# A change to a kernel

A Trainium2 kernel in Tile. Each change is traced through the code before it is run; then its result is given, and at the end why.

## The inputs

From the reference program:

~~~python
kernel_name = 'mk_adaln_d1_jaxref_r4_48d38d'
~~~

The reference program's inputs, by name, type and shape:

~~~text
L0_attn_x: float32 [4, 1024, 256]
L0_attn_w_qkv: float32 [768, 256]
L0_attn_b_qkv: float32 [768]
L0_attn_w_o: float32 [256, 256]
L0_attn_b_o: float32 [256]
L0_ffn_gate_weight: float32 [32, 256]
L0_ffn_e_score_correction_bias: float32 [32]
L0_ffn_experts_gate_up: float32 [32, 256, 256]
L0_ffn_experts_down: float32 [32, 256, 128]
L0_ffn_shared_gate_w: float32 [256, 256]
L0_ffn_shared_up_w: float32 [256, 256]
L0_ffn_shared_down_w: float32 [256, 256]
L0_c: float32 [4, 256]
L0_wmod: float32 [256, 1536]
~~~

## The kernel

This version passes the check below. Parts that the changes do not touch are left out, as marked.

~~~python
from contextlib import ExitStack
import concourse.bass as bass
import concourse.tile as tile
from concourse import mybir
from concourse.masks import make_identity
from concourse._compat import with_exitstack
F32 = mybir.dt.float32
I32 = mybir.dt.int32
AF = mybir.ActivationFunctionType
ALU = mybir.AluOpType
AX = mybir.AxisListType
P = 128
B, S, D = 4, 1024, 256
H, HD = 16, 16
NG = H // 4
VD = HD + 1
VW = H * VD + 15
VW += VW % 2
NT = B * S // P
TB = S // P
KK = D // P
E, I, TOP_K, N_GROUP, TOPK_GROUP = 32, 128, 6, 8, 4
GS = E // N_GROUP
GROUPS = ((0, 1, 2), (3,))
ROUTE_SCALE = 2.5
EPS = 1e-5
NBLK = [-(-(len(bs) * S * TOP_K + E * (P - 1)) // (4 * P)) * 4 for bs in GROUPS]
XW = D + 16
ASIDE = (max(NBLK) + 1) * P
LOWEST = -3.0e38
TAKEN = 3.0e38
# ... lines 32 to 53 left out
):
    nc = tc.nc
    const = ctx.enter_context(tc.tile_pool(name="const", bufs=1))
    psum = ExitStack()
    ps1 = psum.enter_context(tc.tile_pool(name="ps1", bufs=7, space=bass.MemoryType.PSUM))
    ps2 = psum.enter_context(tc.tile_pool(name="ps2", bufs=1, space=bass.MemoryType.PSUM))
    def bank(name):
        return ps1.tile([P, 512], F32, tag="bank", name=name)
    x_sb = const.tile([P, NT, D], F32, name="x_sb")
# ... lines 63 to 65 left out
    ident = const.tile([P, P], F32, name="ident")
    make_identity(nc, ident)
    nhalf = const.tile([P, TB], F32, name="nhalf")
    nc.gpsimd.memset(nhalf, -0.5)
    sa = const.tile([P, KK, B], F32, name="sa")
    ca1 = const.tile([P, KK, B], F32, name="ca1")
    dram = ctx.enter_context(tc.tile_pool(name="dram", bufs=2, space=bass.MemoryType.DRAM))
    mod_rows = dram.tile([B, 4, D], F32, name="mod_rows", bufs=1)
    def run(*steps):
        steps = list(steps)
        while steps:
            for s in list(steps):
                if next(s, s) is s:
                    steps.remove(s)
    def chain(*parts):
        for p in parts:
            yield from p
    lnp = ctx.enter_context(tc.tile_pool(name="lnp", bufs=2))
    fr1 = ctx.enter_context(tc.tile_pool(name="fr1", bufs=1))
    fr2 = ctx.enter_context(tc.tile_pool(name="fr2", bufs=2))
    fr3 = ctx.enter_context(tc.tile_pool(name="fr3", bufs=3))
    fr4 = ctx.enter_context(tc.tile_pool(name="fr4", bufs=B))
    proj = ExitStack()
    prp = proj.enter_context(tc.tile_pool(name="prp", bufs=1, side="right"))
    wq_sb = prp.tile([P, KK, D], F32, name="wq_sb")
    wk_sb = prp.tile([P, KK, D], F32, name="wk_sb")
    wv_sb = prp.tile([P, KK, VW], F32, name="wv_sb")
    bq_sb = prp.tile([P, KK], F32, name="bq_sb")
    bk_sb = prp.tile([P, KK], F32, name="bk_sb")
    bv_sb = prp.tile([P, VW], F32, name="bv_sb")
    attn = ExitStack()
    wp = attn.enter_context(tc.tile_pool(name="wp", bufs=1))
    wo_sb = wp.tile([P, KK, D], F32, name="wo_sb")
    bo_sb = wp.tile([P, D], F32, name="bo_sb")
    with tc.tile_pool(name="setup", bufs=1) as sp:
        cT_sb = sp.tile([P, KK, B], F32, name="cT_sb")
        wmod_sb = sp.tile([P, KK, 6 * D], F32, name="wmod_sb")
# ... lines 103 to 114 left out
        sc = sp.tile([P, KK, B], F32, name="sc")
# ... lines 116 to 132 left out
        rows = sp.tile([B, 4, D], F32, name="rows")
        for half in range(2):
# ... lines 135 to 145 left out
        for part in (0, 3):
            row = rows[:, part, :]
            sgn = sp.tile([B, D], F32, name=f"sgn_{part}", tag="sgn")
            nc.vector.tensor_scalar(sgn, row, 0.0, 2.0, ALU.is_ge, ALU.mult)
            neg = sp.tile([B, D], F32, name=f"neg_{part}", tag="neg")
# ... lines 151 to 154 left out
    def statistics_steps(t0, n, name, res):
        st = lnp.tile([P, TB, 6], F32, name=f"st_{name}_{t0}", tag="st")
        mv = lnp.tile([P, TB, 2], F32, name=f"mv_{name}_{t0}", tag="mv")
        for t in range(n):
            nc.vector.bn_stats(st[:, t, :], x_sb[:, t0 + t, :])
            nc.vector.bn_aggr(mv[:, t, :], st[:, t, :])
            if t % 2:
                yield
        ve = lnp.tile([P, TB], F32, name=f"ve_{name}_{t0}", tag="ve")
        rstd = lnp.tile([P, TB], F32, name=f"rstd_{name}_{t0}", tag="rstd")
        nc.vector.tensor_scalar(ve[:, :n], mv[:, :n, 1], EPS, None, ALU.add)
        nc.gpsimd.tensor_tensor(rstd[:, :n], ve[:, :n], nhalf[:, :n], ALU.pow)
        res[:] = mv, rstd
    def layernorm_T(b, scale1, shift, dst):
        res = []
        yield from statistics_steps(b * TB, TB, "a", res)
        mv, rstd = res
        yield
        for half in range(2):
            xn = fr2.tile([P, 4, D], F32, name=f"xn_{b}_{half}", tag="turn")
# ... lines 175 to 193 left out
    gate_sb = fr1.tile([P, KK, E], F32, name="gate_sb")
    eb_sb = fr1.tile([P, E], F32, name="eb_sb")
    nc.scalar.dma_start(out=gate_sb, in_=gateT)
    nc.scalar.dma_start(out=eb_sb, in_=ebias.partition_broadcast(P))
    ones = fr1.tile([P, P], F32, name="ones")
    nc.gpsimd.memset(ones, 1.0)
    before = fr1.tile([P, P], F32, name="before")
    nc.gpsimd.affine_select(
        before, ones, pattern=[[1, P]], compare_op=ALU.is_gt, fill=0.0, base=0,
        channel_multiplier=-1,
    )
    upto = fr1.tile([P, P], F32, name="upto")
# ... lines 206 to 209 left out
    going = fr1.tile([P, E * TB], F32, name="going")
    nc.gpsimd.memset(going, 1.0)
    nc.gpsimd.memset(going.rearrange("p (e t) -> p e t", t=TB)[:, :, 0:1], 0.0)
    thresholds = fr1.tile([E, NT], F32, name="thresholds")
    own = fr1.tile([P, max(NBLK)], F32, name="own")
    slots = fr1.tile([P, TOP_K], F32, name="slots")
    sources = fr1.tile([P, NT], F32, name="sources")
# ... lines 217 to 220 left out
    for t, pattern, first, mult in (
        (own, [[P, max(NBLK)]], 1, 1), (slots, [[1, TOP_K]], 0, 0),
        (sources, [[P * TOP_K, NT]], ASIDE, TOP_K),
    ):
# ... lines 225 to 228 left out
    xds = [
        dram.tile([n * P, XW], F32, name=f"xd_{i}", bufs=1) for i, n in enumerate(NBLK)
    ]
    yds = [
        dram.tile([ASIDE + len(bs) * S * TOP_K, D], F32, name=f"yd_{i}", bufs=1)
# ... lines 234 to 236 left out
    def after(instruction, names):
        for name in names:
            tc.add_manual_dep(
                instruction.ins, name,
                mybir.DependencyInfo(mybir.DependencyClass.Sync, mybir.DependencyReason.DATA),
                reason="order",
            )
    def clear_steps():
        zero = prp.tile([P, XW], F32, name="zero")
        nc.gpsimd.memset(zero, 0.0)
        for xd, n in zip(xds, NBLK):
            rows = xd.rearrange("(n r p) d -> n p r d", p=P, r=8)
            for i in range(n // 8):
                clear = nc.scalar.dma_start(
                    out=rows[i], in_=zero.unsqueeze(1).to_broadcast([P, 8, XW])
                )
                after(clear, paces[-1:])
                yield
    h2s, h2ds, chosens, combs, ranks, carries, counts, bases, placed = ({} for _ in range(9))
    places, weights, numbers, scatters, backs = ({} for _ in range(5))
    def temp(b, slot, a, c):
        t = fr1.tile([P, TB * (E + 8)], F32, name=f"temp_{b}_{slot}", tag=f"temp{slot}")
        return t[:, : a * c].rearrange("p (a c) -> p a c", c=c)
    def small(name, *shape, dtype=F32):
        return fr1.tile(list(shape), dtype, name=name, tag=name.rsplit("_", 1)[0])
    def front_steps(b):
        mods = small(f"mods_{b}", P, 2, D)
        nc.sync.dma_start(out=mods, in_=mod_rows[b, 1:3, :].partition_broadcast(P))
        res = []
        h2 = h2s[b] = fr2.tile([P, TB, XW], F32, name=f"h2_{b}", tag="h2")
        h2d = h2ds[b] = dram.tile([S, D], F32, name=f"h2d_{b}", bufs=1)
        logits = temp(b, 0, TB, E)
        eng = nc.gpsimd if b + 1 < B else nc.vector
        for half in range(2):
            t0 = half * 4
            yield from statistics_steps(b * TB + t0, 4, "f", res)
            mv, rstd = res
            yield
            for t in range(4):
                h = h2[:, t0 + t, :D]
                nc.vector.tensor_scalar(
                    h, x_sb[:, b * TB + t0 + t, :], mv[:, t, 0:1], rstd[:, t : t + 1],
                    ALU.subtract, ALU.mult,
                )
                eng.tensor_mul(h, h, mods[:, 1, :])
                eng.tensor_add(h, h, mods[:, 0, :])
                yield
            for _ in range(2):
                yield
            nc.sync.dma_start(
                out=h2d[t0 * P : (t0 + 4) * P, :].rearrange("(t p) d -> p t d", p=P),
                in_=h2[:, t0 : t0 + 4, :D],
            )
            h2T = fr2.tile([P, KK, 512], F32, name=f"h2T_{b}_{half}", tag="turn")
            for kk in range(KK):
                pt = bank(f"pt2_{b}_{half}_{kk}")
                for i in range(4):
                    nc.tensor.transpose(
                        pt[:, i * P : (i + 1) * P], h2[:, t0 + i, kk * P : (kk + 1) * P], ident
                    )
                nc.scalar.copy(h2T[:, kk, :], pt)
                yield
            for i in range(0, 4, 2):
# ... lines 300 to 307 left out
                nc.vector.tensor_copy(
                    logits[:, t0 + i : t0 + i + 2, :],
                    pl[:, : 2 * E].rearrange("p (t e) -> p t e", e=E),
                )
                yield
        score = temp(b, 1, TB, E)
        nc.scalar.activation(score, logits, AF.Sigmoid)
        yield
        sfc = temp(b, 2, TB, E)
        nc.vector.tensor_add(sfc, score, eb_sb.unsqueeze(1).to_broadcast([P, TB, E]))
        gsc = small(f"gsc_{b}", P, TB, N_GROUP + 4)
        nc.gpsimd.memset(gsc, LOWEST)
# ... lines 320 to 357 left out
        chosen = chosens[b] = fr3.tile([P, E, TB], F32, name=f"chosen_{b}", tag="chosen")
        chosen_t = chosen.rearrange("p e t -> p t e")
        nc.vector.tensor_scalar(chosen_t, mrep[:, :, :E], TAKEN, None, ALU.is_ge)
        comb = combs[b] = fr3.tile([P, TB, E], F32, name=f"comb_{b}", tag="comb")
# ... lines 362 to 383 left out
        rank = ranks[b] = fr3.tile([P, E, TB], F32, name=f"rank_{b}", tag="rank")
# ... lines 385 to 397 left out
        carry = carries[b] = fr3.tile([P, E], F32, name=f"carry_{b}", tag="carry")
        count = counts[b] = fr3.tile([E, 1], F32, name=f"count_{b}", tag="count")
        if first:
            nc.vector.tensor_copy(carry, pc[:, :E])
            nc.vector.tensor_copy(count, pc[:E, E : E + 1])
        else:
            nc.vector.tensor_add(carry, carries[b - 1], pc[:, :E])
            nc.vector.tensor_add(count, counts[b - 1], pc[:E, E : E + 1])
        yield
    def base_steps(gi):
        bs, nblk = GROUPS[gi], NBLK[gi]
        nt = len(bs) * TB
        above = small(f"above_{gi}", E, NT)[:, :nt]
        nc.vector.tensor_scalar(above, thresholds[:, :nt], counts[bs[-1]], None, ALU.is_lt)
        need = small(f"need_{gi}", E, P)
        nc.vector.tensor_reduce(need[:, 0:1], above, AX.X, ALU.add)
        nc.vector.tensor_scalar(need, ones[:E, :], need[:, 0:1], None, ALU.mult)
        yield
        pb = bank(f"pb_{gi}")
        nc.tensor.matmul(pb[:, :E], need, before[:E, :E], start=True, stop=True)
        nc.tensor.matmul(pb[:E, E : E + 1], upto[:E, :E], need[:, 0:1], start=True, stop=True)
        base = bases[gi] = small(f"base_{gi}", P, E)
        nc.vector.tensor_scalar(base, pb[:, :E], float(P), 1.0, ALU.mult, ALU.add)
        end = small(f"end_{gi}", E, 1)
        nc.vector.tensor_scalar(end, pb[:E, E : E + 1], float(P), None, ALU.mult)
        past = small(f"past_{gi}", E, max(NBLK))[:, :nblk]
        nc.vector.tensor_scalar(past, own[:E, :nblk], end, None, ALU.is_ge)
        yield
        pe = bank(f"pe_{gi}")
        nc.tensor.matmul(pe[0:1, :nblk], ones[:E, 0:1], past, start=True, stop=True)
        number = numbers[gi] = fr1.tile([1, nblk], I32, name=f"number_{gi}")
        nc.vector.tensor_scalar(
            number, pe[0:1, :nblk], float(E - 1), float(2 * I), ALU.min, ALU.mult
        )
        yield
    def place_steps(gi, bs):
        for b in bs:
            place = temp(b, 1, E, TB)
            nc.vector.tensor_add(
                place, ranks[b], bases[gi].unsqueeze(2).to_broadcast([P, E, TB])
            )
            nc.vector.tensor_mul(place, place, chosens[b])
            p8 = placed[b] = fr4.tile([P, TB, 8], F32, name=f"p8_{b}", tag="p8")
            yield
            for t in range(TB):
                nc.vector.max(p8[:, t, :], place[:, :, t])
                if t % 4 == 3:
                    yield
            pi = places[b] = fr4.tile([P, TB, 8], I32, name=f"pi_{b}", tag="pi")
            nc.vector.tensor_scalar(pi, p8, -1.0, 0.0, ALU.add, ALU.max)
            wk = weights[b] = fr4.tile([P, TB, 8], F32, name=f"wk_{b}", tag="wk")
            for k in range(TOP_K):
                is_k = temp(b, 2, TB, E)
                nc.vector.tensor_tensor(
                    is_k, place.rearrange("p e t -> p t e"),
                    p8[:, :, k : k + 1].to_broadcast([P, TB, E]), ALU.is_equal,
                )
                nc.vector.tensor_mul(is_k, is_k, combs[b])
                nc.vector.tensor_reduce(wk[:, :, k], is_k, AX.X, ALU.add)
                yield
    def scatter_steps(gi):
        scatters[gi] = []
        first = GROUPS[gi][0]
        order = GROUPS[gi][::-1]
        for n, b in enumerate(order):
            h2 = h2s[b]
            nc.gpsimd.memset(h2[:, :, D + 8 :], 0.0)
            nc.gpsimd.tensor_copy(h2[:, :, D : D + 8], placed[b])
            t0 = (b - first) * TB
            nc.gpsimd.tensor_copy(h2[:, :, D + 8], sources[:, t0 : t0 + TB])
            for t in range(TB):
                if t == 4 and n == 1:
                    c = order[2]
                    h2s[c] = fr2.tile([P, TB, XW], F32, name=f"h2_again_{c}", tag="h2")
                    nc.gpsimd.dma_start(
                        out=h2s[c][:, :, :D], in_=h2ds[c].rearrange("(t p) d -> p t d", p=P)
                    )
                for k in range(TOP_K):
                    i = nc.gpsimd.indirect_dma_start(
                        out=xds[gi][:, :],
                        out_offset=bass.IndirectOffsetOnAxis(
                            ap=places[b][:, t, k : k + 1], axis=0
                        ),
                        in_=h2s[b][:, t, :], in_offset=None,
                    )
                    scatters[gi].append(i.ins.name)
                    tc.declare_no_dep(i.ins, group=f"scatter_{gi}", reason="rows of their own")
                    tc.add_to_no_dep_group(f"scatter_{gi}", i.ins)
                    after(i, paces[-1:])
                    yield
    ap1 = attn.enter_context(tc.tile_pool(name="ap1", bufs=1))
    ap2 = attn.enter_context(tc.tile_pool(name="ap2", bufs=2))
    ap3 = attn.enter_context(tc.tile_pool(name="ap3", bufs=3))
    qTs, kTs, mxs = [], [], []
    for i in range(3):
        qTs.append(wp.tile([P, S], F32, name=f"qT_{i}"))
        kTs.append(wp.tile([P, S], F32, name=f"kT_{i}"))
        nc.gpsimd.memset(kTs[i], 1.0)
    for i in range(2):
        mxs.append(wp.tile([P, TB, P], F32, name=f"mx_{i}"))
        nc.gpsimd.memset(mxs[i], 0.0)
    NU = B * NG
    NQ = 4 * TB
    hT, v_sb, qcs, kcs, parts, pTs, pos, ovs, ocs, rds, gas = ({} for _ in range(11))
    def hT_steps(b):
        hT[b] = prp.tile([P, KK, S], F32, name=f"hT_{b}", tag="hT")
        yield from layernorm_T(b, ca1, sa, hT[b])
    def v_step(b, i):
        t, cols = i // 2, slice(i % 2 * VW // 2, (i % 2 + 1) * VW // 2)
        if i == 0:
            v_sb[b] = ap2.tile([P, TB, VW], F32, name=f"v_{b}", tag="v")
        pv = bank(f"pv_{b}_{i}")
        for kk in range(KK):
            nc.tensor.matmul(
                pv[:, : VW // 2], hT[b][:, kk, t * P : (t + 1) * P], wv_sb[:, kk, cols],
                start=(kk == 0), stop=(kk == KK - 1),
            )
        nc.vector.tensor_add(v_sb[b][:, t, cols], pv[:, : VW // 2], bv_sb[:, cols])
    def project(n, i):
        b, hg = divmod(n, NG)
        ch = hg // 2
        if i == 0:
            qcs[n] = prp.tile([P, S], F32, name=f"qc_{n}", tag="qc")
            kcs[n] = prp.tile([P, S], F32, name=f"kc_{n}", tag="kc")
        w, cols = (wq_sb, wk_sb)[i // 4], slice(i % 4 * 256, (i % 4 + 1) * 256)
        pq = bank(f"pq_{n}_{i}")
        for kk in range(KK):
# ... lines 525 to 539 left out
    def spread(n):
        nc.gpsimd.memset(qTs[n % 3], 0.0)
        for src, dst in ((qcs[n - n % 2], qTs[n % 3]), (kcs[n - n % 2], kTs[n % 3])):
            for g in range(4):
                r0 = (n % 2 * 4 + g) * HD
                nc.sync.dma_start(out=dst[32 * g : 32 * g + HD, :], in_=src[r0 : r0 + HD, :])
    def maxima(n, m):
        if m == 0:
            parts[n] = ap2.tile([P, 2, TB, 4], F32, name=f"part_{n}", tag="part")
        i, half, pr = m // 4, m // 2 % 2, m % 2
# ... lines 550 to 558 left out
    def take_off_maxima(n, half):
        mx, part, qT = mxs[n % 2], parts[n], qTs[n % 3]
        tiles = slice(4 * half, 4 * half + 4)
        nc.vector.tensor_max(
            mx[:, tiles, :].rearrange("p i (g r) -> p i g r", r=32)[:, :, :, HD],
            part[:, 0, tiles, :], part[:, 1, tiles, :],
        )
        pmx = bank(f"pmx_{n}_{half}")
        for i in range(4):
            nc.tensor.transpose(pmx[:, i * P : (i + 1) * P], mx[:, half * 4 + i, :], ident)
        cols = slice(half * 512, (half + 1) * 512)
        nc.vector.tensor_sub(qT[:, cols], qT[:, cols], pmx)
    def exponentials(n, m):
        half, kc, pr = m // 16, m // 2 % TB, 1 - m % 2
        if m % 2 == 0:
            pTs[n, half, kc] = ap3.tile([P, 4, 512], F32, name=f"pT_{n}_{half}_{kc}", tag="pT")
# ... lines 575 to 584 left out
    def values(n, half, kc):
        b, hg = divmod(n, NG)
        if kc == 0:
            pos[n, half] = ps2.tile([P, 512], F32, name=f"po_{n}_{half}", tag="po")
        for g in range(4):
            v0 = (hg * 4 + g) * VD
            nc.tensor.matmul(
                pos[n, half][32 * g : 32 * g + 32, :],
                v_sb[b][:, kc, v0 : v0 + 32], pTs[n, half, kc][:, g, :],
                start=(kc == 0), stop=(kc == TB - 1),
            )
    def take_values(n, half):
        if half == 0:
            ovs[n] = ap2.tile([P, 2, 512], F32, name=f"ov_{n}", tag="ov")
        nc.vector.tensor_copy(ovs[n][:, half, :], pos[n, half])
    def gather(n):
        b = n // NG
        if n % NG == 0:
            gas[b] = ap2.tile([P, D], F32, name=f"ga_{b}", tag="ga")
            nc.sync.dma_start(out=gas[b], in_=mod_rows[b, 0, :].partition_broadcast(P))
        sums = ap2.tile([64, 64], F32, name=f"sums_{n}", tag="sums")
# ... lines 606 to 613 left out
        od = dram.tile([2, 8, HD, 4, 64], F32, name=f"od_{n}", tag="od")
# ... lines 615 to 619 left out
        ocs[n] = ap2.tile([P, 2, 4, 64], F32, name=f"oc_{n}", tag="oc")
# ... lines 621 to 625 left out
        inv = dram.tile([2, 8, 4, 64], F32, name=f"inv_{n}", tag="inv")
        nc.sync.dma_start(out=inv.rearrange("k r g a -> (k r g) a"), in_=sums)
        rds[n] = ap1.tile([P, 2, 4, 64], F32, name=f"rd_{n}", tag="rd")
# ... lines 629 to 633 left out
    def beside(n):
        return nc.gpsimd if n < NU - 4 else nc.vector
    def normalize(n):
        beside(n).tensor_mul(
            ocs[n].rearrange("p k g a -> p (k g a)"), ocs[n].rearrange("p k g a -> p (k g a)"),
            rds[n].rearrange("p k g a -> p (k g a)"),
        )
    def project_out(n, i):
# ... lines 642 to 650 left out
        tmp = ap2.tile([P, D], F32, name=f"tmp_{n}_{i}", tag="tmp")
        nc.vector.tensor_add(tmp, pp[:, :D], bo_sb)
        xs = x_sb[:, b * TB + 2 * hg + i, :]
        beside(n).tensor_mul(tmp, tmp, gas[b])
        beside(n).tensor_add(xs, xs, tmp)
    regs = [nc.tensor.alloc_register(f"expert_{i}") for i in range(4)]
    gbs = {}
    def load_gb(b):
        if b not in gbs:
            gbs[b] = f2.tile([P, D], F32, name=f"gb_{b}", tag="gb")
            nc.sync.dma_start(out=gbs[b], in_=mod_rows[b, 3, :].partition_broadcast(P))
        return gbs[b]
    def four_tiles(name, src, queue):
        xg = fr2.tile([P, 4, XW], F32, name=f"xg_{name}", tag="turn")
        return xg, queue.dma_start(out=xg[:, :, : src.shape[2]], in_=src)
    def turned(name, xg):
        pt = bank(f"px_{name}").rearrange("p (k j r) -> p k j r", k=KK, j=2)
        for j in range(2):
            for kk in range(KK):
                nc.tensor.transpose(pt[:, kk, j, :], xg[:, j, kk * P : (kk + 1) * P], ident)
        xT = f2.tile([P, KK, 2, P], F32, name=f"xT_{name}", tag="xT")
        nc.scalar.copy(xT, pt)
        return xT
    def shared_steps(b, last=False):
        gb = load_gb(b)
        hv = h2ds[b].rearrange("(n j p) d -> n p j d", p=P, j=4)
        xg, xT = {}, {}
        def turn(n):
            if n == 2:
                xg[1] = four_tiles(f"sh_{b}_{n}", hv[1], nc.scalar)[0]
            xT[n] = turned(f"sh_{b}_{n}", xg[n // 2][:, n % 2 * 2 : n % 2 * 2 + 2, :D])
        xg[0] = four_tiles(f"sh_{b}_0", hv[0], nc.sync if b == 0 else nc.scalar)[0]
        if b == 0:
            yield
        turn(0)
        for n in range(4):
            acts = []
            if n < 3:
                turn(n + 1)
            for s in range(2):
                gu = bank(f"gu_{b}_{n}_{s}").rearrange("p (j r) -> p j r", j=2)
                for j in range(2):
                    for kk in range(KK):
                        nc.tensor.matmul(
                            gu[:, j, :], sw1[:, s, kk, j * I : (j + 1) * I],
                            xT[n][:, kk, :, :].rearrange("p j r -> p (j r)"),
                            start=(kk == 0), stop=(kk == KK - 1),
                        )
                sg = f2.tile([P, 256], F32, name=f"ssg_{b}_{n}_{s}", tag="sg")
                paces.append(nc.scalar.activation(sg, gu[:, 0, :], AF.Silu).ins.name)
                a = f2.tile([P, 256], F32, name=f"sa_{b}_{n}_{s}", tag=("a", "aT")[s])
                nc.vector.tensor_mul(a, sg, gu[:, 1, :])
                acts.append(a)
                yield
            pn = bank(f"pn_{b}_{n}")
            for j in range(2):
                for s in range(2):
                    nc.tensor.matmul(
                        pn[:, j * D : (j + 1) * D], acts[s][:, j * P : (j + 1) * P],
                        sw2[:, s, :], start=(s == 0), stop=(s == 1),
                    )
            t = b * TB + n * 2
            so = f3.tile([P, 2, D], F32, name=f"so_{b}_{n}", tag="y")
            nc.vector.tensor_mul(
                so, pn.rearrange("p (j d) -> p j d", d=D),
                gb.unsqueeze(1).to_broadcast([P, 2, D]),
            )
            nc.vector.tensor_add(x_sb[:, t : t + 2, :], x_sb[:, t : t + 2, :], so)
            if last:
                nc.sync.dma_start(out=out_v[:, t : t + 2, :], in_=x_sb[:, t : t + 2, :])
            yield
    def expert_steps(gi):
        xv = xds[gi].rearrange("(n j p) d -> n p j d", p=P, j=4)
        backs[gi] = []
        n_pairs = NBLK[gi] // 2
        xg, xT, aT, ex, to = {}, {}, {}, {}, {}
        def load(m):
            xg[m], ins = four_tiles(f"{gi}_{m}", xv[m], nc.sync)
            assert len(scatters[gi]) == len(GROUPS[gi]) * TB * TOP_K
            after(ins, scatters[gi])
        def address(m, turned_back):
            slot = f6.tile([P, 4, TOP_K], F32, name=f"slot_{gi}_{m}", tag="slot")
            i = nc.vector.tensor_tensor(
                slot, xg[m][:, :, D : D + TOP_K],
                own[:, 4 * m : 4 * m + 4].unsqueeze(2).to_broadcast([P, 4, TOP_K]),
                ALU.is_equal,
            )
            after(i, turned_back)
            nc.vector.tensor_mul(slot, slot, slots.unsqueeze(1).to_broadcast([P, 4, TOP_K]))
            number = f6.tile([P, 4], F32, name=f"slotn_{gi}_{m}", tag="slotn")
            nc.vector.tensor_reduce(number, slot, AX.X, ALU.add)
            nc.vector.tensor_add(number, number, xg[m][:, :, D + 8])
            to[m] = f6.tile([P, 4], I32, name=f"to_{gi}_{m}", tag="to")
            nc.vector.tensor_max(to[m], number, own[:, 4 * m : 4 * m + 4])
        def turn(n):
            xT[n] = turned(f"{gi}_{n}", xg[n // 2][:, n % 2 * 2 : n % 2 * 2 + 2, :D])
        def up(n):
            ex[n] = []
            for j in range(2):
                reg = regs[2 * (n % 2) + j]
                nc.tensor.reg_load(reg, numbers[gi][0:1, 2 * n + j : 2 * n + j + 1])
                ex[n].append(nc.tensor.snap(reg, min_val=0, max_val=(E - 1) * 2 * I))
            pg = bank(f"pg_{gi}_{n}").rearrange("p (j i) -> p j i", j=2)
            for j in range(2):
# ... lines 755 to 760 left out
            sg = f2.tile([P, 2, I], F32, name=f"sg_{gi}_{n}", tag="sg")
            paces.append(nc.scalar.activation(sg, pg[:, :, :I], AF.Silu).ins.name)
            a = f2.tile([P, 2, I], F32, name=f"a_{gi}_{n}", tag="a")
            nc.vector.tensor_mul(a, sg, pg[:, :, I:])
            return a
        def turn_back(n, a):
            pt = bank(f"pa_{gi}_{n}")
            for j in range(2):
                nc.tensor.transpose(pt[:, j * P : (j + 1) * P], a[:, j, :], ident)
            aT[n] = f2.tile([P, 2, P], F32, name=f"aT_{gi}_{n}", tag="aT")
            return nc.vector.tensor_copy(
                aT[n], pt[:, : 2 * P].rearrange("p (j r) -> p j r", j=2)
            )
        def down(n):
# ... lines 775 to 780 left out
            y = f3.tile([P, 2, D], F32, name=f"y_{gi}_{n}", tag="y")
# ... lines 782 to 799 left out
        for n in range(n_pairs + 1):
# ... lines 801 to 805 left out
            if n < n_pairs:
                i = turn_back(n, a)
            if n % 2 and n + 1 < n_pairs:
                address(n // 2 + 1, [i.ins.name])
                if n + 5 < n_pairs:
# ... lines 811 to 814 left out
    def combine_steps(gi, stores):
        nonlocal n_ring
        assert len(backs[gi]) == NBLK[gi]
        yv = yds[gi][ASIDE:, :].rearrange("(t p k) d -> t p k d", p=P, k=TOP_K)
        summed = []
        def finish(t, acc, store):
            nc.vector.tensor_add(x_sb[:, t, :], x_sb[:, t, :], acc)
            if store:
                nc.sync.dma_start(out=out_v[:, t, :], in_=x_sb[:, t, :])
        for n, b in enumerate(GROUPS[gi]):
            gb = load_gb(b)
            for t in range(TB):
                yks = []
                for i in range(0, TOP_K, 2):
                    yks.append(ring[n_ring % len(ring)])
                    n_ring += 1
                    load = nc.sync.dma_start(out=yks[-1], in_=yv[n * TB + t, :, i : i + 2, :])
                    after(load, backs[gi])
                    after(load, paces[-1:])
                acc = yks[0][:, 0, :]
                nc.scalar.activation(acc, acc, AF.Identity, scale=weights[b][:, t, 0:1])
                for k in range(1, TOP_K):
                    nc.vector.scalar_tensor_tensor(
                        acc, yks[k // 2][:, k % 2, :], weights[b][:, t, k : k + 1], acc,
                        ALU.mult, ALU.add,
                    )
                nc.gpsimd.tensor_mul(acc, acc, gb)
                summed.append((b * TB + t, acc, b in stores))
                if len(summed) > 1:
                    finish(*summed.pop(0))
                yield
        finish(*summed.pop(0))
    jobs = {}
    def at(quad, fn, *args):
        jobs.setdefault(quad, []).append(lambda: fn(*args))
    for b in range(B):
        q = NQ * NG * b
        if b > 0:
            steps = hT_steps(b)
            for k in (10, 11, 12, 13, 14, 15, 16, 17, 25, 26, 27, 29, 31):
                at(q - 3 * NQ + k, lambda s=steps: next(s, None))
            for i in range(8):
                at(q - (2 - i // 4) * NQ + 3 + 2 * (i % 4), project, NG * b, i)
            for i in range(16):
                at(q - (2 - i // 6) * NQ + 11 + 2 * (i % 6) + (i % 6 > 3) * 6, v_step, b, i)
            at(q - NQ + 12, spread, NG * b)
        else:
            for i in range(16):
                at(2 * i + 1, v_step, 0, i)
        for i in range(8):
            at(q + (i // 4) * NQ + 3 + 2 * (i % 4), project, NG * b + 2, i)
# ... lines 866 to 868 left out
    for n in range(NU):
        q = NQ * n
        at(q + 19, take_off_maxima, n, 0)
        at(q + NQ + 1, take_off_maxima, n, 1)
        at(q + NQ + 18, take_values, n, 0)
        last = q + 2 * NQ + 2
        at(last, take_values, n, 1)
        at(last, gather, n)
        if n < NU - 1:
            at(last + 9, normalize, n)
            for i in range(2):
                at(last + 21 + 2 * i, project_out, n, i)
    clear = clear_steps()
    for k in range(sum(NBLK) // 8):
        at(NQ + 8 + 8 * k, lambda: next(clear, None))
    fronts = {b: front_steps(b) for b in range(B)}
    def both(*steps):
        steps = list(steps)
        while steps:
            for s in list(steps):
                if next(s, s) is s:
                    steps.remove(s)
            yield
    routing = chain(fronts[2], base_steps(0), place_steps(0, (2,)))
    placing = place_steps(0, (1, 0))
    scattering = scatter_steps(0)
    for b in range(2):
        for k in range(4 * NQ):
            at(NQ * (NG * b + 5) + 25 + k, lambda s=fronts[b]: next(s, None))
    def third(k):
        if next(routing, routing) is routing:
            next(placing, None)
            for _ in range(2 if k % 7 == 0 else 1):
                next(scattering, None)
        else:
            next(routing, None)
    n_quads = NQ * (NU + 1) + 3
    for k in range(n_quads - NQ * (NG * 2 + 5) - 25):
        at(NQ * (NG * 2 + 5) + 25 + k, third, k)
    for k in range(14):
        at(NQ * NU + 2 + 2 * k, lambda: next(fronts[3], None))
    def switch():
        nonlocal fp, f2, f3, f6, sw1, sw2
        proj.close()
        fp, f2, f3, f6 = (
            ctx.enter_context(
                tc.tile_pool(name=f"f{n}", bufs=n, side="right", reuse_waits="tile")
            )
            for n in (1, 2, 3, 6)
        )
        sw1 = fp.tile([P, 2, KK, 2 * I], F32, name="sw1")
        sw2 = fp.tile([P, 2, D], F32, name="sw2")
        nc.sync.dma_start(out=sw1, in_=sguT.rearrange("s p k i -> p s k i"))
        nc.sync.dma_start(out=sw2, in_=sdnT.rearrange("s p d -> p s d"))
        for b in range(2):
            load_gb(b)
    fp = f2 = f3 = f6 = sw1 = sw2 = None
    at(NQ * NU + 1, switch)
    at(NQ * NU + 28, lambda: next(shared, None))
    shared = chain(shared_steps(0), shared_steps(1))
    run(hT_steps(0))
    for i in range(8):
        project(0, i)
    spread(0)
    for quad in range(n_quads):
        n, m = divmod(quad, NQ)
        if n < NU:
            maxima(n, m)
        n, m = divmod(quad - NQ, NQ)
        if 0 <= n < NU:
            exponentials(n, m)
        n, m = divmod(quad - NQ - 4, NQ)
        if 0 <= n < NU and m % 2 == 0:
            values(n, m // 16, m // 2 % TB)
        for job in jobs.get(quad, ()):
            job()
    psum.close()
    ps1 = ctx.enter_context(
        tc.tile_pool(name="ps1f", bufs=8, space=bass.MemoryType.PSUM, reuse_waits="tile")
    )
    routing = chain(fronts[3], base_steps(1), place_steps(1, (3,)))
    sending = scatter_steps(1)
    for n, _ in enumerate(shared):
        if n == 8:
            normalize(NU - 1)
        elif n == 10:
            for i in range(2):
                project_out(NU - 1, i)
            attn.close()
            wide = ctx.enter_context(tc.tile_pool(name="wide", bufs=1, reuse_waits="tile"))
            wgu = wide.tile([P, KK, E * 2 * I], F32, name="wgu")
            wdn = wide.tile([P, E * D], F32, name="wdn")
            assert D == 2 * I
            for q in range(4):
                w = slice(q * E * D // 4, (q + 1) * E * D // 4)
                for kk in range(KK):
                    nc.sync.dma_start(out=wgu[:, kk, w], in_=guT[:, kk, w])
                nc.sync.dma_start(out=wdn[:, w], in_=dnT[:, w])
        elif n > 10:
            for _ in range(2 if n % 2 else 1):
                next(routing, None)
        for _ in range(2 if n % 4 == 0 else 1):
            next(scattering, None)
    run(scattering)
    n = 0
    for n, _ in enumerate(expert_steps(0)):
        if next(routing, routing) is not routing:
            if n % 2:
                next(routing, None)
        elif n % 4:
            next(sending, None)
    run(sending)
    for i in range(2):
        rows = fr2.tile([P, TB, XW], F32, name=f"y_rows_{i}", tag="h2")
        ring.extend(rows[:, j : j + 2, :D] for j in range(0, TB, 2))
    combining = combine_steps(0, (0, 1))
    for n, _ in enumerate(expert_steps(1)):
        if n % 4:
            next(combining, None)
    combining = chain(combining, combine_steps(1, (3,)))
    for n, _ in enumerate(chain(shared_steps(3), shared_steps(2, last=True))):
        if n % 3:
            next(combining, None)
    run(combining)
def _layout(i):
    import numpy as np
    f = {k: np.asarray(v) for k, v in i.items()}
    def chunks(a):
        return a.reshape(KK, P, -1).transpose(1, 0, 2)
    qkv = f["L0_attn_w_qkv"].reshape(H, 3, HD, D)
    qkv_b = f["L0_attn_b_qkv"].reshape(H, 3, HD)
    wv = np.zeros((D, VW), np.float32)
    wv[:, : H * VD].reshape(D, H, VD)[:, :, :HD] = qkv[:, 2].transpose(2, 0, 1)
    bv = np.zeros((1, VW), np.float32)
    bv[0, : H * VD].reshape(H, VD)[:, :HD] = qkv_b[:, 2]
    bv[0, : H * VD].reshape(H, VD)[:, HD] = 1.0
    wo = f["L0_attn_w_o"].T.reshape(4, 4, HD, D).transpose(1, 0, 2, 3)
    gu = f["L0_ffn_experts_gate_up"].transpose(0, 2, 1)
    sg, su = f["L0_ffn_shared_gate_w"], f["L0_ffn_shared_up_w"]
    sgu = np.stack([np.concatenate([sg[s], su[s]]).T for s in (slice(0, I), slice(I, 2 * I))])
    return {
        "x": f["L0_attn_x"].reshape(NT * P, D),
        "cT": chunks(f["L0_c"].T),
        "wmod": chunks(f["L0_wmod"]),
        "wqT": chunks(qkv[:, 0].reshape(D, D).T),
        "wkT": chunks(qkv[:, 1].reshape(D, D).T),
        "wvT": chunks(wv),
        "bq": qkv_b[:, 0].reshape(KK, P).T,
        "bk": qkv_b[:, 1].reshape(KK, P).T,
        "bv": bv,
        "woT": chunks(wo.reshape(D, D)),
        "bo": f["L0_attn_b_o"].reshape(1, D),
        "gateT": chunks(f["L0_ffn_gate_weight"].T),
        "ebias": f["L0_ffn_e_score_correction_bias"].reshape(1, E),
        "guT": gu.reshape(E, KK, P, 2 * I).transpose(2, 1, 0, 3).reshape(P, KK, -1),
        "dnT": f["L0_ffn_experts_down"].transpose(2, 0, 1).reshape(I, -1),
        "sguT": sgu.reshape(2, KK, P, 2 * I).transpose(0, 2, 1, 3),
        "sdnT": f["L0_ffn_shared_down_w"].T.reshape(2, I, D),
    }
def kernel(**inputs):
# ... lines 1029 to 1033 left out
    for name, a in _layout(inputs).items():
        a = np.ascontiguousarray(a)
        arrays[f"in_{name}_dram"] = a
        args.append(
            nc.dram_tensor(
# ... lines 1039 to 1041 left out
    args.append(nc.dram_tensor("out_dram", (NT * P, D), F32, kind="ExternalOutput").ap())
# ... lines 1043 to 1047 left out
~~~

## The check

Each version is built for the chip and then run in the instruction-level simulator with its race detector on. The run must end, and the outputs must be finite and agree with the reference within bounds. A version can fail by a data race, a semaphore race, a deadlock, NaN or inf, wrong values, a read of memory that it has not written, or a refusal by the build. The simulator fills memory that was never written with NaN and refuses most reads of bytes that still belong to an earlier tile. Tile gives a tile its slot at its first write; tiles of one tag take their slots in the order in which the code first writes them, while other ready work may be reordered; a deadlock over slots is found when the kernel is built. The race detector takes semaphore waits and drains, with what follows from them, as order. Queue order serves between TensorE's matmuls and transposes, except in the row-tile case below; on another engine it does not order a compute instruction's write after an earlier compute instruction's read, whatever the distance. It also counts as data races, when nothing orders them, two engines on one PSUM bank and 32-partition quadrant, reads included; two matmuls from different row tiles of one tiling mode into one bank and quadrant; and two Pool instructions in which different Q7 cores both read or both write the same 16 partitions, the cores being counted from each operand's start partition. A wait on an engine's compute instruction covers its earlier compute instructions. Most reads of SBUF or PSUM bytes last written under another tensor's name are refused, padding included.

## Change 1, to the kernel above

~~~diff
--- before.py
+++ after.py
@@ -258,41 +258,59 @@
         t = fr1.tile([P, TB * (E + 8)], F32, name=f"temp_{b}_{slot}", tag=f"temp{slot}")
         return t[:, : a * c].rearrange("p (a c) -> p a c", c=c)
     def small(name, *shape, dtype=F32):
-        return fr1.tile(list(shape), dtype, name=name, tag=name.rsplit("_", 1)[0])
+        return fr1.tile(list(shape), dtype, name=name, tag=name.split("_", 1)[0])
     def front_steps(b):
         mods = small(f"mods_{b}", P, 2, D)
         nc.sync.dma_start(out=mods, in_=mod_rows[b, 1:3, :].partition_broadcast(P))
         res = []
-        h2 = h2s[b] = fr2.tile([P, TB, XW], F32, name=f"h2_{b}", tag="h2")
         h2d = h2ds[b] = dram.tile([S, D], F32, name=f"h2d_{b}", bufs=1)
         logits = temp(b, 0, TB, E)
         eng = nc.gpsimd if b + 1 < B else nc.vector
         for half in range(2):
             t0 = half * 4
+            tokens = h2d[t0 * P : (t0 + 4) * P, :].rearrange("(t p) d -> p t d", p=P)
             yield from statistics_steps(b * TB + t0, 4, "f", res)
             mv, rstd = res
+            shift = small(f"shift_{b}_{half}", P, 4)
+            if b == B - 1:
+                nc.vector.scalar_tensor_tensor(
+                    shift, mv[:, :4, 0], -1.0, rstd[:, :4], ALU.mult, ALU.mult
+                )
             yield
+            if b == B - 1 and half == 0:
+                rows = fr2.tile([P, 4, XW], F32, name=f"rows_{b}", tag="turn")
+            else:
+                if b not in h2s:
+                    h2s[b] = fr2.tile([P, TB, XW], F32, name=f"h2_{b}", tag="h2")
+                if b == B - 1:
+                    nc.sync.dma_start(
+                        out=h2s[b][:, :4, :D],
+                        in_=h2d[: 4 * P, :].rearrange("(t p) d -> p t d", p=P),
+                    )
+                rows = h2s[b][:, t0 : t0 + 4, :]
             for t in range(4):
-                h = h2[:, t0 + t, :D]
-                nc.vector.tensor_scalar(
-                    h, x_sb[:, b * TB + t0 + t, :], mv[:, t, 0:1], rstd[:, t : t + 1],
-                    ALU.subtract, ALU.mult,
-                )
+                h = rows[:, t, :D]
+                x_t = x_sb[:, b * TB + t0 + t, :]
+                if b == B - 1:
+                    nc.scalar.activation(
+                        h, x_t, AF.Identity, scale=rstd[:, t : t + 1], bias=shift[:, t : t + 1]
+                    )
+                else:
+                    nc.vector.tensor_scalar(
+                        h, x_t, mv[:, t, 0:1], rstd[:, t : t + 1], ALU.subtract, ALU.mult
+                    )
                 eng.tensor_mul(h, h, mods[:, 1, :])
                 eng.tensor_add(h, h, mods[:, 0, :])
                 yield
             for _ in range(2):
                 yield
-            nc.sync.dma_start(
-                out=h2d[t0 * P : (t0 + 4) * P, :].rearrange("(t p) d -> p t d", p=P),
-                in_=h2[:, t0 : t0 + 4, :D],
-            )
+            nc.sync.dma_start(out=tokens, in_=rows[:, :, :D])
             h2T = fr2.tile([P, KK, 512], F32, name=f"h2T_{b}_{half}", tag="turn")
             for kk in range(KK):
                 pt = bank(f"pt2_{b}_{half}_{kk}")
                 for i in range(4):
                     nc.tensor.transpose(
-                        pt[:, i * P : (i + 1) * P], h2[:, t0 + i, kk * P : (kk + 1) * P], ident
+                        pt[:, i * P : (i + 1) * P], rows[:, i, kk * P : (kk + 1) * P], ident
                     )
                 nc.scalar.copy(h2T[:, kk, :], pt)
                 yield
@@ -416,7 +434,7 @@
         pb = bank(f"pb_{gi}")
         nc.tensor.matmul(pb[:, :E], need, before[:E, :E], start=True, stop=True)
         nc.tensor.matmul(pb[:E, E : E + 1], upto[:E, :E], need[:, 0:1], start=True, stop=True)
-        base = bases[gi] = small(f"base_{gi}", P, E)
+        base = bases[gi] = fr1.tile([P, E], F32, name=f"base_{gi}")
         nc.vector.tensor_scalar(base, pb[:, :E], float(P), 1.0, ALU.mult, ALU.add)
         end = small(f"end_{gi}", E, 1)
         nc.vector.tensor_scalar(end, pb[:E, E : E + 1], float(P), None, ALU.mult)
@@ -430,13 +448,14 @@
             number, pe[0:1, :nblk], float(E - 1), float(2 * I), ALU.min, ALU.mult
         )
         yield
+    def place_step(gi, b):
+        place = temp(b, 1, E, TB)
+        nc.vector.tensor_add(place, ranks[b], bases[gi].unsqueeze(2).to_broadcast([P, E, TB]))
+        nc.vector.tensor_mul(place, place, chosens[b])
+        return place
     def place_steps(gi, bs):
         for b in bs:
-            place = temp(b, 1, E, TB)
-            nc.vector.tensor_add(
-                place, ranks[b], bases[gi].unsqueeze(2).to_broadcast([P, E, TB])
-            )
-            nc.vector.tensor_mul(place, place, chosens[b])
+            place = place_step(gi, b)
             p8 = placed[b] = fr4.tile([P, TB, 8], F32, name=f"p8_{b}", tag="p8")
             yield
             for t in range(TB):
@@ -445,20 +464,23 @@
                     yield
             pi = places[b] = fr4.tile([P, TB, 8], I32, name=f"pi_{b}", tag="pi")
             nc.vector.tensor_scalar(pi, p8, -1.0, 0.0, ALU.add, ALU.max)
-            wk = weights[b] = fr4.tile([P, TB, 8], F32, name=f"wk_{b}", tag="wk")
-            for k in range(TOP_K):
-                is_k = temp(b, 2, TB, E)
-                nc.vector.tensor_tensor(
-                    is_k, place.rearrange("p e t -> p t e"),
-                    p8[:, :, k : k + 1].to_broadcast([P, TB, E]), ALU.is_equal,
-                )
-                nc.vector.tensor_mul(is_k, is_k, combs[b])
-                nc.vector.tensor_reduce(wk[:, :, k], is_k, AX.X, ALU.add)
-                yield
+    def weight_steps(gi, b):
+        place = place_step(gi, b)
+        wk = weights[b] = fr4.tile([P, TB, 8], F32, name=f"wk_{b}", tag="wk")
+        yield
+        for k in range(TOP_K):
+            is_k = temp(b, 2, TB, E)
+            nc.vector.tensor_tensor(
+                is_k, place.rearrange("p e t -> p t e"),
+                placed[b][:, :, k : k + 1].to_broadcast([P, TB, E]), ALU.is_equal,
+            )
+            nc.vector.tensor_mul(is_k, is_k, combs[b])
+            nc.vector.tensor_reduce(wk[:, :, k], is_k, AX.X, ALU.add)
+            yield
     def scatter_steps(gi):
         scatters[gi] = []
         first = GROUPS[gi][0]
-        order = GROUPS[gi][::-1]
+        order = GROUPS[gi][1:] + GROUPS[gi][:1]
         for n, b in enumerate(order):
             h2 = h2s[b]
             nc.gpsimd.memset(h2[:, :, D + 8 :], 0.0)
@@ -671,21 +693,21 @@
         xT = f2.tile([P, KK, 2, P], F32, name=f"xT_{name}", tag="xT")
         nc.scalar.copy(xT, pt)
         return xT
-    def shared_steps(b, last=False):
+    def shared_steps(b, n0=0, n1=4, last=False):
         gb = load_gb(b)
         hv = h2ds[b].rearrange("(n j p) d -> n p j d", p=P, j=4)
         xg, xT = {}, {}
         def turn(n):
-            if n == 2:
+            if n == 2 and n > n0:
                 xg[1] = four_tiles(f"sh_{b}_{n}", hv[1], nc.scalar)[0]
             xT[n] = turned(f"sh_{b}_{n}", xg[n // 2][:, n % 2 * 2 : n % 2 * 2 + 2, :D])
-        xg[0] = four_tiles(f"sh_{b}_0", hv[0], nc.sync if b == 0 else nc.scalar)[0]
+        xg[n0 // 2] = four_tiles(f"sh_{b}_{n0}", hv[n0 // 2], nc.sync if b == 0 else nc.scalar)[0]
         if b == 0:
             yield
-        turn(0)
-        for n in range(4):
+        turn(n0)
+        for n in range(n0, n1):
             acts = []
-            if n < 3:
+            if n < n1 - 1:
                 turn(n + 1)
             for s in range(2):
                 gu = bank(f"gu_{b}_{n}_{s}").rearrange("p (j r) -> p j r", j=2)
@@ -729,7 +751,7 @@
             assert len(scatters[gi]) == len(GROUPS[gi]) * TB * TOP_K
             after(ins, scatters[gi])
         def address(m, turned_back):
-            slot = f6.tile([P, 4, TOP_K], F32, name=f"slot_{gi}_{m}", tag="slot")
+            slot = f4.tile([P, 4, TOP_K], F32, name=f"slot_{gi}_{m}", tag="slot")
             i = nc.vector.tensor_tensor(
                 slot, xg[m][:, :, D : D + TOP_K],
                 own[:, 4 * m : 4 * m + 4].unsqueeze(2).to_broadcast([P, 4, TOP_K]),
@@ -737,10 +759,10 @@
             )
             after(i, turned_back)
             nc.vector.tensor_mul(slot, slot, slots.unsqueeze(1).to_broadcast([P, 4, TOP_K]))
-            number = f6.tile([P, 4], F32, name=f"slotn_{gi}_{m}", tag="slotn")
+            number = f4.tile([P, 4], F32, name=f"slotn_{gi}_{m}", tag="slotn")
             nc.vector.tensor_reduce(number, slot, AX.X, ALU.add)
             nc.vector.tensor_add(number, number, xg[m][:, :, D + 8])
-            to[m] = f6.tile([P, 4], I32, name=f"to_{gi}_{m}", tag="to")
+            to[m] = f4.tile([P, 4], I32, name=f"to_{gi}_{m}", tag="to")
             nc.vector.tensor_max(to[m], number, own[:, 4 * m : 4 * m + 4])
         def turn(n):
             xT[n] = turned(f"{gi}_{n}", xg[n // 2][:, n % 2 * 2 : n % 2 * 2 + 2, :D])
@@ -822,7 +844,8 @@
             if store:
                 nc.sync.dma_start(out=out_v[:, t, :], in_=x_sb[:, t, :])
         for n, b in enumerate(GROUPS[gi]):
-            gb = load_gb(b)
+            gb = fp.tile([P, D], F32, name=f"gc_{b}", tag="gc")
+            nc.sync.dma_start(out=gb, in_=mod_rows[b, 3, :].partition_broadcast(P))
             for t in range(TB):
                 yks = []
                 for i in range(0, TOP_K, 2):
@@ -839,7 +862,7 @@
                         ALU.mult, ALU.add,
                     )
                 nc.gpsimd.tensor_mul(acc, acc, gb)
-                summed.append((b * TB + t, acc, b in stores))
+                summed.append((b * TB + t, acc, b * TB + t in stores))
                 if len(summed) > 1:
                     finish(*summed.pop(0))
                 yield
@@ -889,32 +912,35 @@
                 if next(s, s) is s:
                     steps.remove(s)
             yield
-    routing = chain(fronts[2], base_steps(0), place_steps(0, (2,)))
-    placing = place_steps(0, (1, 0))
+    routing = chain(fronts[2], base_steps(0), place_steps(0, (1,)))
+    placing = place_steps(0, (2, 0))
     scattering = scatter_steps(0)
     for b in range(2):
         for k in range(4 * NQ):
             at(NQ * (NG * b + 5) + 25 + k, lambda s=fronts[b]: next(s, None))
     def third(k):
-        if next(routing, routing) is routing:
-            next(placing, None)
-            for _ in range(2 if k % 7 == 0 else 1):
-                next(scattering, None)
-        else:
-            next(routing, None)
+        for _ in range(2 if k > 14 and k % 2 else 1):
+            if next(routing, routing) is routing:
+                next(placing, None)
+                n_scatters = 1 if k >= NQ * NU - NQ * (NG * 2 + 5) - 25 or k % 4 == 3 else 2
+                for _ in range(n_scatters):
+                    next(scattering, None)
+                break
+    for k in range(13):
+        at(NQ * (NG * 2 + 3) + 30 + 2 * k, lambda: next(fronts[2], None))
     n_quads = NQ * (NU + 1) + 3
     for k in range(n_quads - NQ * (NG * 2 + 5) - 25):
         at(NQ * (NG * 2 + 5) + 25 + k, third, k)
-    for k in range(14):
+    for k in range(13):
         at(NQ * NU + 2 + 2 * k, lambda: next(fronts[3], None))
     def switch():
-        nonlocal fp, f2, f3, f6, sw1, sw2
+        nonlocal fp, f2, f3, f4, sw1, sw2
         proj.close()
-        fp, f2, f3, f6 = (
+        fp, f2, f3, f4 = (
             ctx.enter_context(
                 tc.tile_pool(name=f"f{n}", bufs=n, side="right", reuse_waits="tile")
             )
-            for n in (1, 2, 3, 6)
+            for n in (1, 2, 3, 4)
         )
         sw1 = fp.tile([P, 2, KK, 2 * I], F32, name="sw1")
         sw2 = fp.tile([P, 2, D], F32, name="sw2")
@@ -922,7 +948,7 @@
         nc.sync.dma_start(out=sw2, in_=sdnT.rearrange("s p d -> p s d"))
         for b in range(2):
             load_gb(b)
-    fp = f2 = f3 = f6 = sw1 = sw2 = None
+    fp = f2 = f3 = f4 = sw1 = sw2 = None
     at(NQ * NU + 1, switch)
     at(NQ * NU + 28, lambda: next(shared, None))
     shared = chain(shared_steps(0), shared_steps(1))
@@ -948,8 +974,11 @@
     )
     routing = chain(fronts[3], base_steps(1), place_steps(1, (3,)))
     sending = scatter_steps(1)
+    weighing = weight_steps(0, 0)
     for n, _ in enumerate(shared):
-        if n == 8:
+        if n < 8:
+            next(weighing, None)
+        elif n == 8:
             normalize(NU - 1)
         elif n == 10:
             for i in range(2):
@@ -965,29 +994,39 @@
                     nc.sync.dma_start(out=wgu[:, kk, w], in_=guT[:, kk, w])
                 nc.sync.dma_start(out=wdn[:, w], in_=dnT[:, w])
         elif n > 10:
-            for _ in range(2 if n % 2 else 1):
-                next(routing, None)
-        for _ in range(2 if n % 4 == 0 else 1):
+            next(routing, None)
+        for _ in range(1 + n % 2):
             next(scattering, None)
     run(scattering)
+    weighing = chain(weighing, weight_steps(0, 1), weight_steps(0, 2))
     n = 0
-    for n, _ in enumerate(expert_steps(0)):
+    for k, _ in enumerate(expert_steps(0)):
         if next(routing, routing) is not routing:
+            if k % 2:
+                next(routing, None)
+        else:
+            next(weighing, None)
+            n += 1
             if n % 2:
-                next(routing, None)
-        elif n % 4:
+                next(sending, None)
+    weighing = chain(weighing, weight_steps(1, 3))
+    for _ in shared_steps(2, 0, 2):
+        next(weighing, None)
+        for _ in range(2):
             next(sending, None)
     run(sending)
     for i in range(2):
         rows = fr2.tile([P, TB, XW], F32, name=f"y_rows_{i}", tag="h2")
         ring.extend(rows[:, j : j + 2, :D] for j in range(0, TB, 2))
-    combining = combine_steps(0, (0, 1))
+    combining = combine_steps(0, range(2 * TB + 4))
     for n, _ in enumerate(expert_steps(1)):
+        next(weighing, None)
         if n % 4:
             next(combining, None)
-    combining = chain(combining, combine_steps(1, (3,)))
-    for n, _ in enumerate(chain(shared_steps(3), shared_steps(2, last=True))):
-        if n % 3:
+    run(combining)
+    combining = combine_steps(1, range(3 * TB, NT))
+    for n, _ in enumerate(chain(shared_steps(3), shared_steps(2, 2, 4, last=True))):
+        if n > 1 and n % 3 != 1:
             next(combining, None)
     run(combining)
 def _layout(i):
~~~

### Trace

1. Hunks in order.
- `small` derives its tag from the first underscore. `front_steps` gains a [P,4] `shift`, a staging tile `rows_3` (fr2 "turn"), a late `h2s[3]` with a reload from `h2d`, and a ScalarE normalisation for b=3.
- `base` gets its own fr1 tile. `place_steps` loses the weights, which move to `weight_steps` (temp1, temp2, "wk").
- The scatter order becomes (1,2,0). `shared_steps` gets n0 and n1.
- Pool f6 becomes f4. `combine_steps` uses "gc" in fp and stores per tile.
- The schedule is changed: `third`, 13 early steps of fronts[2], 13 instead of 14 of fronts[3], and the tail loops.

2. Tags of `small`. `mods_`, `gsc_`, `above_`, `need_`, `end_` and `past_` have one underscore, so their tags stay. `shift_{b}_{half}` becomes "shift" with one buffer. For b<3 it is never written, so it takes no slot. Names of `small` in left-out lines of front_steps cannot be checked.

3. Does `base_1` overwrite `bases[0]`, which `weight_steps(0, 1)` reads after `base_steps(1)`? `fr1.tile([P, E], F32, name=f"base_{gi}")` has no tag, like `number_{gi}`. `numbers[0]` is likewise read in `expert_steps(0)` while `number_1` is written in that loop, and this works with bufs=1, so the two names likely have separate slots. Likely closed.

4. Segments of front_steps, from printed yields: statistics 2, one after shift, 4 tokens, 2 idle, 2 kk, 2 logits, so 13 per half. Fronts[2] gets 13 nexts at quads 382 to 406 and reads x_sb tiles 16..19. `project_out` writes those at `last + 21 + 2 * i`: n=8 gives 343 and 345, n=9 gives 375 and 377. Next 14 is in `third(0)` at quad 441, reading from tile 20. n=10 ends at 409, and n=11 at 439 and 441, with that job registered before `third`. Every tile is updated before it is read.

5. Fronts[3]: first half at 514 to 538, tiles 24..27, written by 505. The second half starts at n=11 of the shared loop. n=14 wrote tiles 28 and 29 at 535 and 537, and `project_out(NU - 1, i)` runs at n == 10. Tiles 28..31 are ready.

6. New operands. `shift` = (mean * -1) * rstd on VectorE, then Identity with [P,1] scale and bias. The Trainium skill states that ACTIVATE computes func(scale*in+bias) with per-partition pointer operands, so x*rstd - mean*rstd equals the old formula up to rounding. Shift is written before the first activation, and Tile orders the engines. Legal and equivalent.

7. Turn tag (2 slots). `rows_3` takes one, `h2T_3_0` the other; both are used up by 538. `sh_0_0` comes at 540 and waits only for earlier instructions. Later the order is sh_0_2 (n=3), sh_1_0 (n=12), sh_1_2 (n=15), h2T_3_1 (n=20). No cycle.

8. H2 tag (2 slots). h2_0, h2_1; h2_2 takes h2_0's slot, as `h2_again_0` replaces h2_0 for scattering. With order (1,2,0), `c = order[2]` is 0, loaded at scatter 72 after the 48 of b=1. h2_3 is first written around n=14 and needs h2_2 free, which is scatter 96. `third` has 547-416-25=106 trips. If routing ends near k=35, there are about 36*1.75+35=98 scatters, plus 21 over n=0..13, so 96 is passed. The reload covers `[:, :4, :D]` and follows `tokens` into the same `h2d`; half 1 writes 4..7, and the scatter's memset and copy fill columns D and up. All bytes have a writer.

9. Python keys. `placing` gives `places[2]` on its 4th next, against 48 scatters of b=1; b=0 is done by the 7th. Ready in time.

10. Does rank_3 (fr3, 3 slots) evict rank_0 before `weight_steps(0, 0)` reads it? That generator needs 7 nexts; `if n < 8: next(weighing, None)` gives 8, while fronts[3] resumes at n=11 and writes rank_3 only after the score. The same holds for chosen_3 and comb_3.

11. Could temp1 and temp2 form a cycle, score waiting for `place` and an `is_k` waiting for `sfc`? This needs weight steps interleaved with score. n=11..23 gives 13 routing nexts, ending at yield 26, before `score = temp(b, 1, TB, E)`. In the expert loop `next(weighing, None)` stands in the else, reached only when routing is exhausted. Tile order is therefore sequential.

12. Weights before use: weight_steps(0,1) and (0,2) need 14 nexts in about 70 remaining trips of `expert_steps(0)`. weight_steps(1,3) needs 7, and 6 come in `shared_steps(2, 0, 2)`, the rest in `expert_steps(1)`. The trip count is partly left out, but `n_pairs` is 88 and 40 and the loop runs n_pairs+1 times. Sufficient.

13. Gate tiles. gb_2 takes gb_0's slot after shared(0); gb_3 takes gb_1's. `shared_steps(2, 2, 4)` reuses the cached gb_2, which nothing evicted. "gc" has one slot; each load after the first waits for the earlier multiplies. It adds 1 KiB to fp, and f4 gives some back; the space total cannot be formed.

14. Partial shared: (2,0,2) loads hv[0] and turns 0 and 1. (2,2,4) loads `xg[1]`, skips the reload because `n > n0` is false, and turns 2 and 3 from slices 0:2 and 2:4. Indices fit.

15. Stores. Combine 0 stores tiles 0..19, whose shared part precedes in code. Tiles 20..23 are stored by `last=True` after `run(combining)`. For 24..31: at n=2 shared adds 24 and 25, and combine starts tile 24; at n=3 it finishes 24. At n=5 pair 26,27 is added and 25 finishes; n=6 finishes 26. At n=11 pair 30,31 is added and 29 finishes; n=12 finishes 30; n=14 finishes 31. Each store follows both additions.

16. f4: `to[m]` is written one pair-of-pairs ahead; 4 buffers exceed the two live ones that the printed calls imply. The scatter in `down` is left out, as is whether any f6 remains there.

17. Weighing: no printed line fails. The riskiest access is the late `weight_steps(0, 0)` read of ranks[0] and temp1 beside fronts[3], closed by `if n < 8` against `elif n > 10`. A pass is forecast, with residual doubt over left-out yields and space.

Verdict before the run: it passes the check (chance of passing: 81 in 100).

### Result

The version passed the check.

## Why change 1 passed

A near version deadlocked:

~~~text
DeadlockException: Deadlock detected!
Tile gb_2_15118 (needed by I-15119, InstDMACopy from kernel.py::675) is waiting for a slot of tag 'gb' of pool 'f2' (bufs=2); all of that tag's slots are held by gb_0_10063, gb_1_10065.
Tile base_1_11673 (needed by I-11674, InstTensorScalarPtr from kernel.py::430) is waiting for a slot of tag 'base' of pool 'fr1' (bufs=1); all of that tag's slots are held by base_0_8997.
Tile xg_0_9_11767 (needed by I-11768, InstDMACopy from kernel.py::679) is waiting for a slot of tag 'turn' of pool 'fr2' (bufs=2); all of that tag's slots are held by xg_0_7_11561, xg_0_8_11663.
[cut]
~~~

From that version to this one (the hunks that bear on the fault; 16 others are left out):

~~~diff
--- before.py
+++ after.py
@@ -427,5 +435,5 @@
         nc.tensor.matmul(pb[:, :E], need, before[:E, :E], start=True, stop=True)
         nc.tensor.matmul(pb[:E, E : E + 1], upto[:E, :E], need[:, 0:1], start=True, stop=True)
-        base = bases[gi] = small(f"base_{gi}", P, E)
+        base = bases[gi] = fr1.tile([P, E], F32, name=f"base_{gi}")
         nc.vector.tensor_scalar(base, pb[:, :E], float(P), 1.0, ALU.mult, ALU.add)
         end = small(f"end_{gi}", E, 1)
@@ -837,5 +845,6 @@
                 nc.sync.dma_start(out=out_v[:, t, :], in_=x_sb[:, t, :])
         for n, b in enumerate(GROUPS[gi]):
-            gb = load_gb(b)
+            gb = fp.tile([P, D], F32, name=f"gc_{b}", tag="gc")
+            nc.sync.dma_start(out=gb, in_=mod_rows[b, 3, :].partition_broadcast(P))
             for t in range(TB):
                 yks = []
~~~

The easiest places to break are two slots whose old tile is still read after the new tile is written.

`bases[0]` is read by `weight_steps(0, 1)` and `weight_steps(0, 2)`, coded after `base_steps(1)`. This version gives each group its own tile: `base = bases[gi] = fr1.tile([P, E], F32, name=f"base_{gi}")`. The near version used `small`, one slot of tag `base`; its message shows `base_1` waiting on `base_0`. That closes a cycle: base_0's release needs the later `place` tiles, these follow place_3 in the one `temp1` slot, and place_3 reads base_1. That same-tag tiles are first written in code order comes from the check's text; that a slot is freed only when all accesses to its old tile are done is how Tile releases a tile. In the starting kernel `place_steps(0, ...)` had made all its base reads before `base_steps(1)`.

`gb_2` waits on `gb_0` and `gb_1`: `shared_steps(2, ...)` now starts before `combine_steps(0, ...)`, which in the near version still read the gates through `load_gb(b)`. Here combine owns `gc`. Formerly gb_2 was first written after the combining of b=0. How that wait closes is likely through `paces` and the `y` slots that `so` shares; no run isolates it. The `turn` wait is likely a consequence.

On a chip. No chip run of this version is shown, and a pass in the simulator leaves that open.

The trace in hindsight. The forecast was right. Steps 3 and 13 decided it: separate `base` slots, and gb_0's last reader being shared(0) because combine uses `gc`. Step 3 named the late reader but not the cycle a shared slot would form; step 17 ranked `weight_steps(0, 0)` riskiest, whereas the near run points to base and gb. Recounts agree: 106 trips, 21 scatters over n=0..13, 88 and 40 pairs, routing next 26 at n=23, tile 31 finished at n=14. Step 8's "near k=35" and step 12's "about 70" were guesses over left-out yields, and step 16 rested on left-out `down`. The pass settles the space and leftover-f6 doubts for the build and the simulator only.

To carry over. When a reader is moved later, or a tile's first write earlier, list each tile it reads whose tag has few slots, and check that no later tile of that tag that must take that tile's slot is first written before that reader in code order while the reader depends on it.
